# A change to a kernel

A Trainium2 kernel in Tile for eight cores. Each change is traced through the code before it is run; then its result is given, and at the end why.

## The inputs

From the reference program:

~~~python
kernel_name = 'mk_hybrid_d1_jaxref_r8_8b538b'
~~~

The reference program's inputs, by name, type and shape, before any split over the cores:

~~~text
L0_attn_a_x: bfloat16 [2, 1024, 128]
L0_attn_a_Wq: bfloat16 [128, 128]
L0_attn_a_Wk: bfloat16 [128, 128]
L0_attn_a_Wv: bfloat16 [128, 128]
L0_attn_a_Wo: bfloat16 [128, 128]
L0_attn_a_bo: bfloat16 [128]
L0_attn_b_Wq: bfloat16 [128, 128]
L0_attn_b_bq: bfloat16 [128]
L0_attn_b_Wk: bfloat16 [128, 128]
L0_attn_b_bk: bfloat16 [128]
L0_attn_b_Wv: bfloat16 [128, 128]
L0_attn_b_bv: bfloat16 [128]
L0_attn_b_Wo: bfloat16 [128, 128]
L0_attn_b_bo: bfloat16 [128]
L0_attn_b_gamma: bfloat16 [128]
L0_attn_b_beta: bfloat16 [128]
L0_ffn_router_w: bfloat16 [128, 8]
L0_ffn_router_b: bfloat16 [8]
L0_ffn_w1: bfloat16 [8, 128, 1024]
L0_ffn_w2: bfloat16 [8, 512, 128]
~~~

## The kernel

This version passes the check below.

~~~python
import numpy as np
import concourse.bass as bass
from concourse import mybir
BF = mybir.dt.bfloat16
F32 = mybir.dt.float32
ACT = mybir.ActivationFunctionType
ALU = mybir.AluOpType
AX = mybir.AxisListType
ENG = mybir.EngineType
GROUPS = [list(range(8))]
P = 128
LNEXP = "natural_log_exp_and_others"
ISQ = float(1.0 / np.sqrt(8.0))
SHIFT = 1.15
C_ID, C_CAUSAL, C_SUB, C_C8, C_C448, C_E64, C_THR, C_TH3, C_IND, C_SEL, C_PW, C_N = 0, 128, 256, 260, 268, 276, 284, 308, 332, 348, 364, 367
def input_shard_spec():
    return {"L0_attn_a_x": ("core_a", None, None)}
def _const_table():
    k = np.arange(P)
    t = np.zeros((P, C_N), np.float32)
    t[:, C_ID:C_ID + 128] = np.eye(P)
    t[:, C_CAUSAL:C_CAUSAL + 128] = k[:, None] <= k[None, :]
    for s in range(4):
        t[:96, C_SUB + s] = (k[:96] % 32) // 8 == s
        t[96 + s, C_SUB + s] = 1.0
    e = np.arange(8)
    t[:, C_C8:C_C8 + 8] = 8 - e
    t[:, C_C448:C_C448 + 8] = 448 - 64 * e
    t[:, C_E64:C_E64 + 8] = 64 * e
    t[:, C_THR:C_THR + 24] = np.tile(64.0 * np.arange(1, 4), 8)
    t[:, C_TH3:C_TH3 + 24] = np.repeat(np.arange(3), 8)
    t[:, C_IND:C_IND + 16] = k[:, None] // 8 == np.arange(16)[None, :]
    t[:, C_PW:C_PW + 3] = 8.0 ** np.arange(3)
    for g in range(4):
        for s in range(4):
            t[4 * g + s, C_SEL + 4 * g + s] = -1.0
    return t
def _core_table():
    t = np.zeros((4, P, 3), np.float32)
    c = np.arange(P) // 32
    for j in range(4):
        t[j, :, 0] = c < j
        t[j, :, 1] = -(c >= j).astype(np.float32)
        t[j, :, 2] = -256.0 * (4 - j) + 1e-5
    return t.reshape(4 * P, 3)
def kernel(tc, ins, outs):
    with tc.manual_schedule(engines={ENG.PE, ENG.Activation, ENG.DVE, ENG.Pool, ENG.SP}):
        _kernel(tc, ins, outs)
def _kernel(tc, ins, outs):
    nc = tc.nc
    x = ins["L0_attn_a_x"]
    out = outs[0]
    V, S, T, G = nc.vector, nc.scalar, nc.tensor, nc.gpsimd
    D = nc.sync
    const_d = nc.inline_tensor(_const_table())
    core_d = nc.inline_tensor(_core_table())
    with tc.sbuf_pool(name="w", bufs=1) as w, tc.sbuf_pool(name="act", bufs=1) as a, tc.sbuf_pool(name="rot", bufs=6) as rot:
        warm = w.tile([P, 512], BF, name="warm")
        V.memset(warm[:], 0.0)
        pid = D.partition_id()
        jj = D.snap(pid & 3)
        x_sb = w.tile([P, 8, P], BF, name="x_sb")
        D.dma_start(out=x_sb[:], in_=x[0].rearrange("(p b) c -> p b c", b=8))
        xo_sb = w.tile([P, 2, P], BF, name="xo_sb")
        D.dma_start(out=xo_sb[:], in_=x[0, bass.ds(jj * 256, 256), :].rearrange("(b p) c -> p b c", p=P))
        wa = w.tile([P, 4, P], BF, name="wa")
        cst = w.tile([P, C_N], F32, name="cst")
        S.dma_start(out=cst[:], in_=const_d[:, :])
        for i, n in ((0, "Wq"), (1, "Wk"), (3, "Wo"), (2, "Wv")):
            S.dma_start(out=wa[:, i, :], in_=ins["L0_attn_a_" + n][:, :])
        S.preload_act_table_set(LNEXP)
        ct = w.tile([P, 3], F32, name="ct")
        D.dma_start(out=ct[:], in_=core_d[bass.ds(jj * 128, 128), :])
        xr_sb = w.tile([P, 2, P], BF, name="xr_sb")
        D.dma_start(out=xr_sb[:], in_=x[0, bass.ds(jj * 256, 256), :].rearrange("(p b) c -> p b c", b=2))
        def bcast_row(name, key, n):
            t = w.tile([P, n], BF, name=name)
            D.dma_start(out=t[:], in_=ins[key][:].rearrange("(o n) -> o n", o=1).broadcast_to([P, n]))
            return t
        bo_a = bcast_row("bo_a", "L0_attn_a_bo", P)
        rw = w.tile([P, 8], BF, name="rw")
        D.dma_start(out=rw[:], in_=ins["L0_ffn_router_w"][:, :])
        rb = bcast_row("rb", "L0_ffn_router_b", 8)
        w1 = w.tile([P, 8, 1024], BF, name="w1")
        w2 = w.tile([P, 8, 4, P], BF, name="w2")
        w1o = [w.tile([P, 1024], BF, name="w1o%d" % q) for q in range(3)]
        w2o = [w.tile([P, 4, P], BF, name="w2o%d" % q) for q in range(3)]
        for e in range(8):
            D.dma_start(out=w1[:, e, :], in_=ins["L0_ffn_w1"][e])
            D.dma_start(out=w2[:, e, :, :], in_=ins["L0_ffn_w2"][e].rearrange("(k p) d -> p k d", p=P))
        wb = w.tile([P, 4, P], BF, name="wb")
        for i, n in enumerate(("Wq", "Wk", "Wv", "Wo")):
            D.dma_start(out=wb[:, i, :], in_=ins["L0_attn_b_" + n][:, :])
        bq1 = w.tile([1, P], BF, name="bq1")
        D.dma_start(out=bq1[:], in_=ins["L0_attn_b_bq"][:].rearrange("(o n) -> o n", o=1))
        bv = w.tile([P, 1], BF, name="bv")
        D.dma_start(out=bv[:], in_=ins["L0_attn_b_bv"][:].rearrange("(p o) -> p o", o=1))
        bo_b = bcast_row("bo_b", "L0_attn_b_bo", P)
        gam = bcast_row("gam", "L0_attn_b_gamma", P)
        bet = bcast_row("bet", "L0_attn_b_beta", P)
        ident = cst[:, C_ID:C_ID + 128]
        causal = cst[:, C_CAUSAL:C_CAUSAL + 128]
        sub = cst[:, C_SUB:C_SUB + 4]
        c8 = cst[:, C_C8:C_C8 + 8]
        c448 = cst[:, C_C448:C_C448 + 8]
        thr = cst[:, C_THR:C_THR + 24]
        th3 = cst[:, C_TH3:C_TH3 + 24]
        pidv = V.partition_id()
        av = V.snap(pidv & 4)
        avT = T.snap(T.partition_id() & 4)
        eps = w.tile([P, 1], F32, name="eps")
        V.memset(eps[:], 1e-5)
        ones32 = w.tile([P, P], F32, name="ones32")
        V.memset(ones32[:], 1.0)
        at = a.tile([P, 2, 256], F32, name="at")
        V.memset(at[:, 1, 0:128], 0.0)
        xm = a.tile([P, 8, 129], F32, name="xm")
        V.memset(xm[:, :, 128:129], 1.0)
        ones_b = w.tile([P, 256], BF, name="ones_b")
        G.memset(ones_b[:], 1.0)
        ones24 = w.tile([P, 24], F32, name="ones24")
        G.memset(ones24[:], 1.0)
        scan = [a.tile([P, 25], F32, name="scan%d" % i) for i in range(2)]
        for i in range(2):
            G.memset(scan[i][:, 0:1], 0.0)
        kst = w.tile([P, 4, 1024], BF, name="kst")
        vst = w.tile([P, 8, 16, 17], BF, name="vst")
        slot_id = w.tile([P, 704], mybir.dt.float16, name="slot_id")
        G.iota(slot_id[:], pattern=[[1, 704]], base=0, channel_multiplier=0, allow_small_or_imprecise_dtypes=True)
        G.memset(kst[96:100, :, :], 1.0)
        G.memset(vst[:, :, :, 16:17], 1.0)
        def warm_pe(ps, n):
            for _ in range(n):
                T.matmul(ps, warm[:, 0:128], warm[:, 0:ps.shape[-1]], start=True, stop=True)
        def rstd(var, tag, nb, scale=1.0, a=a):
            lnv = a.tile([P, nb], F32, name="lnv_" + tag)
            r = a.tile([P, nb], F32, name="r_" + tag)
            S.activation(lnv[:], var, ACT.Ln, bias=eps[:], scale=scale)
            S.activation(r[:], lnv[:], ACT.Exp, scale=-0.5)
            return r
        def stats2(srcs, tag):
            st = a.tile([P, 2, 6], F32, name="st_" + tag)
            mv = a.tile([P, 2, 2], F32, name="mv_" + tag)
            for b in range(2):
                V.bn_stats(st[:, b, :], srcs[b])
                V.bn_aggr(mv[:, b, :], st[:, b, :])
            return mv
        def ln_apply(dst, src, mv, r, b):
            V.tensor_scalar(dst, src, mv[:, b, 0:1], r[:, b:b + 1], ALU.subtract, ALU.mult)
        rw32 = w.tile([P, 8], F32, name="rw32")
        csum = w.tile([P, 8], F32, name="csum")
        with tc.psum_pool(name="psA", bufs=1) as pa:
            wps = pa.tile([P, 512], F32, name="wps")
            warm_pe(wps, 8)
            ident_b = w.tile([P, P], BF, name="ident_b")
            V.tensor_copy(ident_b[:], ident)
            a_ps = pa.tile([P, P], F32, name="a_ps")
            b_ps = pa.tile([P, P], F32, name="b_ps")
            ab = w.tile([P, 2, P], F32, name="ab")
            T.matmul(a_ps[:], wa[:, 0, :], wa[:, 1, :], start=True, stop=True)
            S.activation(ab[:, 0, :], a_ps[:], ACT.Copy, scale=0.01)
            warm_pe(wps[:], 2)
            tp = pa.tile([P, P], BF, name="woT_ps", tag="s_ps")
            T.transpose(tp[:], wa[:, 3, :], ident_b[:])
            woT = w.tile([P, P], BF, name="woT")
            S.copy(woT[:], tp[:])
            warm_pe(wps[:], 2)
            T.matmul(b_ps[:], wa[:, 2, :], woT[:], start=True, stop=True)
            S.copy(ab[:, 1, :], b_ps[:])
            warm_pe(wps[:], 1)
            mvo = stats2([xo_sb[:, 0, :], xo_sb[:, 1, :]], "o")
            ro = rstd(mvo[:, :, 1], "o", 2)
            st8 = a.tile([P, 8, 6], F32, name="st8")
            for b in range(8):
                V.bn_stats(st8[:, b, :], x_sb[:, b, :])
                if b == 2:
                    xon = a.tile([P, 2, P], F32, name="xon")
                    for q in range(2):
                        ln_apply(xon[:, q, :], xo_sb[:, q, :], mvo, ro, q)
            xoT_ps = pa.tile([P, 256], F32, name="xoT_ps")
            for b in range(2):
                T.transpose(xoT_ps[:, b * P:(b + 1) * P], xon[:, b, :], ident)
            warm_pe(wps[:], 1)
            xoT = a.tile([P, 256], F32, name="xoT")
            S.copy(xoT[:], xoT_ps[:])
            mean = a.tile([P, 8], F32, name="mean8")
            dm = a.tile([P, 8], F32, name="dm8")
            var = a.tile([P, 8], F32, name="var8")
            V.tensor_tensor(dm[:], st8[:, :, 1], st8[:, :, 4], ALU.subtract)
            V.tensor_tensor(var[:], st8[:, :, 2], st8[:, :, 5], ALU.add)
            V.scalar_tensor_tensor(dm[:], dm[:], 32.0, dm[:], ALU.mult, ALU.mult)
            V.tensor_tensor(mean[:], st8[:, :, 1], st8[:, :, 4], ALU.add)
            V.tensor_tensor(var[:], var[:], dm[:], ALU.add)
            r8 = rstd(var[:], "x", 8, 1.0 / 128)
            V.tensor_scalar(mean[:], mean[:], 0.5, None, ALU.mult)
            g_ps = pa.tile([P, 256], F32, name="g_ps")
            T.matmul(g_ps[:], ab[:, 0, :], xoT[:], start=True, stop=True)
            warm_pe(wps[:], 2)
            gT = a.tile([P, 256], F32, name="gT")
            S.copy(gT[:], g_ps[:])
            wr = a.tile([P, 8], F32, name="wr8")
            V.tensor_scalar(wr[:], r8[:], ct[:, 0:1], None, ALU.mult)
            wn = a.tile([P, 8], F32, name="wn8")
            V.scalar_tensor_tensor(wn[:], mean[:], -1.0, wr[:], ALU.mult, ALU.mult)
            for b in range(8):
                if b in (2, 5, 7):
                    S.activation(xm[:, b, 0:128], x_sb[:, b, :], ACT.Identity, scale=wr[:, b:b + 1], bias=wn[:, b:b + 1])
                else:
                    V.tensor_scalar(xm[:, b, 0:128], x_sb[:, b, :], wr[:, b:b + 1], wn[:, b:b + 1], ALU.mult, ALU.add)
            ur = a.tile([P, 8], F32, name="ur8")
            un = a.tile([P, 8], F32, name="un8")
            uh = a.tile([P, 2, 8], BF, name="uh8")
            uns = a.tile([P, 1], F32, name="uns")
            G.tensor_copy(rw32[:], rw[:])
            G.tensor_scalar(ur[:], r8[:], ct[:, 1:2], None, ALU.mult)
            G.tensor_copy(uh[:, 0, :], ur[:])
            G.tensor_tensor(un[:], mean[:], ur[:], ALU.mult)
            G.tensor_tensor(uh[:, 1, :], ur[:], uh[:, 0, :], ALU.subtract)
            at_ps = [pa.tile([P, 256], F32, name="at_ps%d" % k, tag=("xoT_ps", "g_ps")[k]) for k in range(2)]
            m_ps = pa.tile([P, 129], F32, name="m_ps")
            xv_ps = pa.tile([P, 2, P], F32, name="xv_ps")
            T.matmul(at_ps[0][:], xoT[:, 0:128], gT[:], start=True, stop=True)
            for b in range(2):
                T.matmul(xv_ps[:, b, :], xoT[:, b * P:(b + 1) * P], ab[:, 1, :], start=True, stop=True)
            T.matmul(at_ps[1][:, 128:256], xoT[:, 128:256], gT[:, 128:256], start=True, stop=True)
            for b in range(8):
                T.matmul(m_ps[:], xm[:, b, 0:128], xm[:, b, :], start=(b == 0), stop=(b == 7))
            V.scalar_tensor_tensor(at[:, 0, 0:128], at_ps[0][:, 0:128], 1.0, causal, ALU.add, ALU.mult)
            V.scalar_tensor_tensor(at[:, 1, 128:256], at_ps[1][:, 128:256], 1.0, causal, ALU.add, ALU.mult)
            S.activation(at[:, 0, 128:256], at_ps[0][:, 128:256], ACT.Identity, bias=ones32[:, 0:1])
            V.tensor_reduce(uns[:], un[:], AX.X, ALU.add, negate=True)
            xv = a.tile([P, 2, 129], F32, name="xv")
            G.memset(xv[:, :, 128:129], 1.0)
            S.copy(xv[:, :, 0:128], xv_ps[:])
            cs_ps = pa.tile([P, 8], F32, name="cs_ps", tag="wps")
            T.matmul(cs_ps[:], ones32[:], rw32[:], start=True, stop=True)
            S.copy(csum[:], cs_ps[:])
            s_ps = pa.tile([P, 1], F32, name="s_ps")
            for k in range(2):
                for b in range(8):
                    T.matmul(s_ps[:], x_sb[:, b, :], uh[:, k, b:b + 1], start=(k == 0 and b == 0), stop=False)
            T.matmul(s_ps[:], ones32[:], uns[:], start=False, stop=True)
            m_sb = a.tile([P, 129], F32, name="m_sb")
            S.copy(m_sb[:], m_ps[:])
            s_sb = a.tile([P, 1], F32, name="s_sb")
            V.tensor_copy(s_sb[:], s_ps[:])
            mb = a.tile([P, 129], F32, name="mb")
            mb_ps = pa.tile([P, P], F32, name="mb_ps", tag="a_ps")
            V.tensor_copy(mb[:, 128:129], m_sb[:, 128:129])
            y_ps = [pa.tile([P, 129], F32, name="y_ps%d" % b, tag=("b_ps", "xv_ps")[b]) for b in range(2)]
            def y_own(b):
                for k in range(2):
                    T.matmul(y_ps[b][:], at[:, k, b::2], xv[:, k, :], start=(k == 0), stop=False)
            y_own(0)
            T.matmul(mb_ps[:], m_sb[:, 0:128], ab[:, 1, :], start=True, stop=True)
            S.copy(mb[:, 0:128], mb_ps[:])
            T.matmul(y_ps[0][:, 0:128], s_sb[:].broadcast_to([P, P]), ab[:, 1, :], start=False, stop=False)
            T.matmul(y_ps[1][:], at[:, 0, 1::2], xv[:, 0, :], start=True, stop=False)
            T.matmul(y_ps[0][:], gT[:, 0::2], mb[:], start=False, stop=True)
            T.matmul(y_ps[1][:], at[:, 1, 1::2], xv[:, 1, :], start=False, stop=False)
            T.matmul(y_ps[1][:, 0:128], s_sb[:].broadcast_to([P, P]), ab[:, 1, :], start=False, stop=False)
            T.matmul(y_ps[1][:], gT[:, 1::2], mb[:], start=False, stop=True)
            xob = a.tile([P, 2, P], F32, name="xob")
            for b in range(2):
                G.tensor_tensor(xob[:, b, :], xr_sb[:, b, :], bo_a[:], ALU.add)
            den = a.tile([P, 2], F32, name="den")
            x1 = a.tile([P, 2, P], F32, name="x1")
            for b in range(2):
                V.tensor_scalar(den[:, b:b + 1], y_ps[b][:, 128:129], ct[:, 2:3], None, ALU.add)
                V.reciprocal(den[:, b:b + 1], den[:, b:b + 1])
                V.scalar_tensor_tensor(x1[:, b, :], y_ps[b][:, 0:128], den[:, b:b + 1], xob[:, b, :], ALU.mult, ALU.add)
        ind_b = w.tile([P, 16], BF, name="ind_b")
        wqk = w.tile([P, 2, 4, 3, 32], BF, name="wqk")
        upper_b = w.tile([P, P], BF, name="upper_b")
        e64_b = w.tile([1, 8], BF, name="e64_b")
        wo32 = w.tile([P, P], F32, name="wo32")
        sel_b = w.tile([16, 16], BF, name="sel_b")
        sub_b = w.tile([P, 4], BF, name="sub_b")
        wk2 = w.tile([P, P], F32, name="wk2")
        wkh = w.tile([P, 16], F32, name="wkh")
        bqr = w.tile([1, 4, 3, 32], BF, name="bqr")
        fb = {}
        def early_consts():
            G.tensor_tensor(upper_b[:], causal, ident, ALU.subtract)
            G.tensor_copy(e64_b[:], cst[0:1, C_E64:C_E64 + 8])
        def late_consts():
            G.tensor_tensor(wk2[:], wb[:, 1, :], wb[:, 1, :], ALU.mult)
            for k in range(3):
                G.tensor_copy(wqk[:, 0, :, k, :], wb[:, 0, :].rearrange("p (g i) -> p g i", g=4))
                G.tensor_copy(bqr[:, :, k, :], bq1[:].rearrange("p (g i) -> p g i", g=4))
                G.tensor_copy(wqk[:, 1, :, k, :], wb[:, 1, :].rearrange("p (g i) -> p g i", g=4))
            G.tensor_copy(wo32[:], wb[:, 3, :])
            G.tensor_copy(sel_b[:], cst[0:16, C_SEL:C_SEL + 16])
        bob = a.tile([P, P], F32, name="bob")
        bqs = w.tile([P, 5], F32, name="bqs")
        G.memset(bqs[:], 0.0)
        def weight_consts(pf):
            ps = pf.tile([P, 149], F32, name="wc_ps", tag="b4")
            for g in range(4):
                T.matmul(ps[0:96, g:g + 1], bqr[:, g, :, :].rearrange("p a b -> p (a b)"), ones_b[0:1, 0:1], start=True, stop=True)
            T.matmul(ps[:, 4:5], bq1[:], ones_b[0:1, 0:1], start=True, stop=True)
            T.matmul(ps[:, 5:21], ones32[:], wkh[:], start=True, stop=True)
            T.matmul(ps[:, 21:149], bv[:].broadcast_to([P, P]), wb[:, 3, :], start=True, stop=True)
            return ps
        def weight_consts_evac(ps):
            V.scalar_tensor_tensor(ind_b[:], ps[:, 5:21], SHIFT * SHIFT, cst[:, C_IND:C_IND + 16], ALU.mult, ALU.mult)
            V.tensor_copy(bqs[0:96, 0:4], ps[0:96, 0:4])
            V.tensor_copy(bqs[:, 4:5], ps[:, 4:5])
            V.tensor_tensor(bob[:], ps[:, 21:149], bo_b[:], ALU.add)
        def ffn(xin, tag, hl, res, a=a):
            nk = 2 if hl else 1
            sc = scan[0 if hl else 1]
            with tc.psum_pool(name="psF" + tag, bufs=1, reuse_waits="tile") as pf, tc.psum_pool(name="psG" + tag, bufs=3, reuse_waits="tile") as pg:
                wps = pf.tile([P, 512], F32, name="wps", tag="b2")
                t_ps = pf.tile([P, 2, P], F32, name="t_ps", tag="b0")
                lg_ps = pf.tile([P, 2, 8], F32, name="lg_ps", tag="b1")
                rt_ps = pf.tile([P, 5, 8], F32, name="rt_ps", tag="b3")
                tT = a.tile([P, 2, P], F32, name="tT_" + tag)
                st = a.tile([P, 2, 6], F32, name="st_" + tag)
                mv = a.tile([P, 2, 2], F32, name="mv_" + tag)
                for b in range(2):
                    T.transpose(t_ps[:, b, :], xin[b], ident)
                    S.copy(tT[:, b, :], t_ps[:, b, :])
                for b in range(2):
                    T.matmul(lg_ps[:, b, :], tT[:, b, :], rw32[:], start=True, stop=True)
                warm_pe(wps[:], 8)
                for b in range(2):
                    V.bn_stats(st[:, b, :], xin[b])
                    V.bn_aggr(mv[:, b, :], st[:, b, :])
                r = rstd(mv[:, :, 1], tag, 2, a=a)
                lt = a.tile([P, 2, 8], F32, name="lt_" + tag)
                ng = a.tile([P, 2, 8], F32, name="ng_" + tag)
                mn = a.tile([P, 2], F32, name="mn_" + tag)
                key = a.tile([P, 2, 8], F32, name="key_" + tag)
                km = a.tile([P, 2], F32, name="km_" + tag)
                oh = a.tile([P, 2, 8], BF, name="oh_" + tag)
                nmr = a.tile([P, 2], F32, name="nmr_" + tag)
                for b in range(2):
                    V.scalar_tensor_tensor(lt[:, b, :], csum[:], mv[:, b, 0:1], lg_ps[:, b, :], ALU.mult, ALU.subtract)
                for b in range(2):
                    V.scalar_tensor_tensor(ng[:, b, :], lt[:, b, :], r[:, b:b + 1], rb[:], ALU.mult, ALU.subtract)
                V.scalar_tensor_tensor(nmr[:], mv[:, :, 0], -1.0, r[:], ALU.mult, ALU.mult)
                xnf = a.tile([P, 2, P], F32, name="xnf_" + tag)
                xh = a.tile([P, nk, 2, P], BF, name="xh_" + tag)
                for b in range(2):
                    if hl:
                        S.activation(xnf[:, b, :], xin[b], ACT.Identity, scale=r[:, b:b + 1], bias=nmr[:, b:b + 1])
                        G.tensor_copy(xh[:, 0, b, :], xnf[:, b, :])
                        G.tensor_tensor(xh[:, 1, b, :], xnf[:, b, :], xh[:, 0, b, :], ALU.subtract)
                    else:
                        S.activation(xh[:, 0, b, :], xin[b], ACT.Identity, scale=r[:, b:b + 1], bias=nmr[:, b:b + 1])
                V.tensor_reduce(mn[:], ng[:], AX.X, ALU.min)
                for b in range(2):
                    V.scalar_tensor_tensor(key[:, b, :], ng[:, b, :], mn[:, b:b + 1], c8, ALU.is_equal, ALU.mult)
                V.tensor_reduce(km[:], key[:], AX.X, ALU.max)
                V.tensor_tensor(oh[:], key[:], km[:].unsqueeze(2).broadcast_to([P, 2, 8]), ALU.is_equal)
                ex = a.tile([P, 2, 8], F32, name="ex_" + tag)
                prob = a.tile([P, 2], F32, name="prob_" + tag)
                for b in range(2):
                    S.activation(ex[:, b, :], ng[:, b, :], ACT.Exp, scale=-1.0, bias=mn[:, b:b + 1], accum_out=prob[:, b:b + 1])
                S.preload_act_table(ACT.Silu)
                one = ones_b[:, 0:128]
                T.matmul(rt_ps[:, 0, :], one, oh[:, 0, :], start=True, stop=False)
                T.matmul(rt_ps[:, 0, :], one, oh[:, 1, :], start=False, stop=True)
                T.matmul(rt_ps[:, 1, :], upper_b[:], oh[:, 0, :], start=True, stop=True)
                T.matmul(rt_ps[:, 2, :], one, oh[:, 0, :], start=True, stop=False)
                T.matmul(rt_ps[:, 2, :], upper_b[:], oh[:, 1, :], start=False, stop=True)
                T.matmul(rt_ps[:, 3, :], upper_b[:], oh[:, 0, :], start=True, stop=False)
                T.matmul(rt_ps[:, 3, :], one[0:1, :], e64_b[:], start=False, stop=True)
                T.matmul(rt_ps[:, 4, :], one, oh[:, 0, :], start=True, stop=False)
                T.matmul(rt_ps[:, 4, :], upper_b[:], oh[:, 1, :], start=False, stop=False)
                T.matmul(rt_ps[:, 4, :], one[0:1, :], e64_b[:], start=False, stop=True)
                warm_pe(wps[:], 5)
                ov = a.tile([P, 8, 3], F32, name="ov_" + tag)
                dd = a.tile([P, 8], F32, name="dd_" + tag)
                ohg = a.tile([P, 2, 8], F32, name="ohg_" + tag)
                pa_ = a.tile([P, 2, 8], F32, name="pa_" + tag)
                sa = a.tile([P, 2], F32, name="sa_" + tag)
                sb = a.tile([P, 2], F32, name="sb_" + tag)
                V.tensor_tensor(ov[:], rt_ps[:, 0, :].unsqueeze(2).broadcast_to([P, 8, 3]), thr.rearrange("p (a b) -> p a b", a=8), ALU.is_gt)
                V.scalar_tensor_tensor(ohg[:], rt_ps[:, 1:3, :], 64.0, oh[:], ALU.is_ge, ALU.mult)
                V.tensor_tensor_scan(sc[:, 1:25], ones24[:], ov[:].rearrange("p a b -> p (a b)"), 0.0, ALU.mult, ALU.add)
                V.tensor_tensor(pa_[:], oh[:], rt_ps[:, 3:5, :], ALU.mult)
                V.scalar_tensor_tensor(dd[:], sc[:, 0:22:3], 64.0, c448, ALU.mult, ALU.add)
                V.tensor_reduce(sa[:], pa_[:], AX.X, ALU.add)
                for b in range(2):
                    V.scalar_tensor_tensor(pa_[:, b, :], ohg[:, b, :], 1.0, dd[:], ALU.mult, ALU.mult, accum_out=sb[:, b:b + 1])
                disp = a.tile([P, 2, 704], BF, name="disp_" + tag)
                for b in range(2):
                    V.tensor_scalar(disp[:, b, :], slot_id[:], sb[:, b:b + 1], sa[:, b:b + 1], ALU.subtract, ALU.is_equal)
                oc = a.tile([1, 3, 8], F32, name="oc_" + tag)
                oe = a.tile([1, 3], F32, name="oe_" + tag)
                op = a.tile([1, 3], F32, name="op_" + tag)
                oi = a.tile([1, 1], mybir.dt.int32, name="oi_" + tag)
                V.tensor_tensor(oc[:], sc[0:1, 3:25:3].unsqueeze(1).broadcast_to([1, 3, 8]), th3[0:1].rearrange("p (a b) -> p a b", a=3), ALU.is_le)
                V.tensor_reduce(oe[:], oc[:], AX.X, ALU.add)
                V.scalar_tensor_tensor(op[:], oe[:], 7.0, cst[0:1, C_PW:C_PW + 3], ALU.min, ALU.mult)
                with nc.allow_low_precision(reason="small integers"):
                    V.tensor_reduce(oi[:], op[:], AX.X, ALU.add)
                packed = D.value_load(oi[0:1, 0:1], min_val=0, max_val=511)
                for q in range(3):
                    reg = D.snap((packed >> (3 * q)) & 7)
                    D.dma_start(out=w1o[q][:], in_=ins["L0_ffn_w1"][bass.ds(reg, 1)].rearrange("a c f -> c (a f)"))
                    D.dma_start(out=w2o[q][:], in_=ins["L0_ffn_w2"][bass.ds(reg, 1)].rearrange("a (k p) d -> p (a k) d", p=P))
                xs = a.tile([P, nk, 704], BF, name="xs_" + tag)
                xa_ps = [[(pg if k else pf).tile([P, 256], F32, name="xa_ps%d%d" % (k, q), tag="h_ps" if k else ("b4", "b2")[q]) for q in range(2)] for k in range(nk)]
                xb_ps = pf.tile([P, nk, 192], F32, name="xb_ps", tag="b3")
                for q in range(2):
                    for k in range(nk):
                        for b in range(2):
                            T.matmul(xa_ps[k][q][:], xh[:, k, b, :], disp[:, b, q * 256:(q + 1) * 256], start=(b == 0), stop=(b == 1))
                for k in range(nk):
                    for b in range(2):
                        T.matmul(xb_ps[:, k, :], xh[:, k, b, :], disp[:, b, 512:704], start=(b == 0), stop=(b == 1))
                for q in range(2):
                    if hl:
                        S.copy(xs[:, 0, q * 256:(q + 1) * 256], xa_ps[0][q][:])
                        V.tensor_copy(xs[:, 1, q * 256:(q + 1) * 256], xa_ps[1][q][:])
                    elif q == 0:
                        S.copy(xs[:, 0, 0:256], xa_ps[0][0][:])
                    else:
                        V.tensor_copy(xs[:, 0, 256:512], xa_ps[0][1][:])
                V.tensor_copy(xs[:, :, 512:704], xb_ps[:])
                dA_ps = pf.tile([P, 4, 2, P], BF, name="dA_ps", tag="b0")
                dB_ps = pf.tile([P, 2, 2, P], BF, name="dB_ps", tag="b1")
                dT = a.tile([P, 6, 2, P], BF, name="dT_" + tag)
                def make_dT():
                    for b in range(2):
                        for c in range(4):
                            T.transpose(dA_ps[:, c, b, :], disp[:, b, c * P:(c + 1) * P], ident_b[:])
                        T.transpose(dB_ps[:, 0, b, :], disp[:, b, 512:640], ident_b[:])
                        T.transpose(dB_ps[0:64, 1, b, :], disp[:, b, 640:704], ident_b[:])
                yA_ps = {}
                u_of = {}
                def up_mm(j):
                    h_ps = pg.tile([P, 8, 64], F32, name="h_ps", tag="h_ps")
                    xsl = xs[:, :, j * 64:(j + 1) * 64]
                    for ch in range(8):
                        wt = w1[:, j, ch * P:(ch + 1) * P] if j < 8 else w1o[j - 8][:, ch * P:(ch + 1) * P]
                        for k in range(nk):
                            T.matmul(h_ps[:, ch, :], wt, xsl[:, k, :], start=(k == 0), stop=(k == nk - 1))
                    return h_ps
                u32_of = {}
                def up_act(j, h_ps):
                    si = rot.tile([P, 256], F32, name="si")
                    S.activation(si[:], h_ps[:, 0:4, :].rearrange("p a b -> p (a b)"), ACT.Silu)
                    u_of[j] = rot.tile([P, nk, 256], BF, name="u%d" % nk)
                    gg = h_ps[:, 4:8, :].rearrange("p a b -> p (a b)")
                    if hl:
                        u32_of[j] = rot.tile([P, 256], F32, name="u32")
                        V.tensor_tensor(u32_of[j][:], si[:], gg, ALU.mult)
                    else:
                        V.tensor_tensor(u_of[j][:, 0, :], si[:], gg, ALU.mult)
                def split(j):
                    if hl:
                        S.copy(u_of[j][:, 0, :], u32_of[j][:])
                        V.tensor_tensor(u_of[j][:, 1, :], u32_of[j][:], u_of[j][:, 0, :], ALU.subtract)
                def down(c):
                    js = (2 * c, 2 * c + 1) if c < 5 else (10,)
                    yA_ps[c] = pf.tile([P, P], F32, name="yA_ps%d" % c, tag=("b2", "b0", "b1", "b3", "b2", "b0")[c])
                    for ch in range(4):
                        for k in range(nk):
                            for j in js:
                                wt = w2[:, j, ch, :] if j < 8 else w2o[j - 8][:, ch, :]
                                T.matmul(yA_ps[c][64 * (j % 2):64 * (j % 2) + 64, :], u_of[j][:, k, ch * 64:(ch + 1) * 64], wt,
                                         start=(ch == 0 and k == 0), stop=(ch == 3 and k == nk - 1))
                ys = a.tile([P, nk, 6, P], BF, name="ys_" + tag)
                def evac(c):
                    n = P if c < 5 else 64
                    S.copy(ys[0:n, 0, c, :], yA_ps[c][0:n, :])
                    if hl:
                        V.tensor_tensor(ys[0:n, 1, c, :], yA_ps[c][0:n, :], ys[0:n, 0, c, :], ALU.subtract)
                def combine(cs, first, last):
                    n = 0
                    for k in range(nk):
                        for c in cs:
                            rows = P if c < 5 else 64
                            for b in range(2):
                                T.matmul(o_ps[b][:], dT[0:rows, c, b, :], ys[0:rows, k, c, :], start=(first and n == 0), stop=(last and n == nk * len(cs) - 1))
                            n += 1
                prev = None
                for j in range(11):
                    h = up_mm(j)
                    up_act(j, h)
                    if prev is not None:
                        split(prev)
                    prev = j
                    if j == 1:
                        make_dT()
                    elif j == 2:
                        V.tensor_copy(dT[:, 0:4, :, :], dA_ps[:])
                    elif j == 3:
                        S.copy(dT[:, 4, :, :], dB_ps[:, 0, :, :])
                        V.tensor_copy(dT[0:64, 5, :, :], dB_ps[0:64, 1, :, :])
                    elif j == 4:
                        V.reciprocal(prob[:], prob[:])
                        if hl:
                            V.tensor_reduce(wkh[:], wk2[:].rearrange("p (h d) -> p h d", h=16), AX.X, ALU.add)
                    elif j == 6 and hl:
                        wc = weight_consts(pf)
                    elif j == 7 and hl:
                        weight_consts_evac(wc)
                    if j >= 4 and j % 2 == 0:
                        down((j - 4) // 2)
                    if j >= 6 and j % 2 == 0:
                        evac((j - 6) // 2)
                split(prev)
                o_ps = [pf.tile([P, P], F32, name="o_ps%d" % b, tag=("b4", "b1")[b]) for b in range(2)]
                down(4)
                evac(3)
                combine((0, 1, 2), True, False)
                evac(4)
                down(5)
                combine((3,), False, False)
                evac(5)
                S.preload_act_table_set(LNEXP)
                combine((4,), False, False)
                combine((5,), False, True)
                if hl:
                    warm_pe(pf.tile([P, 512], F32, name="wps2", tag="b2")[:], 6)
                for b in range(2):
                    V.scalar_tensor_tensor(res[b], o_ps[b][:], prob[:, b:b + 1], xin[b], ALU.mult, ALU.add)
        early_consts()
        late_consts()
        def tail(a, ctxn, cT_ps, o_ps, x3, wps):
            cT = a.tile([P, 2, P], F32, name="cT")
            y = a.tile([P, 2, P], F32, name="yB")
            st = a.tile([P, 2, 6], F32, name="st_Y")
            mv = a.tile([P, 2, 2], F32, name="mv_Y")
            lnv = a.tile([P, 2], F32, name="lnv_Y")
            r = a.tile([P, 2], F32, name="r_Y")
            x3g = a.tile([P, 2, P], F32, name="x3g")
            for b in range(2):
                T.transpose(cT_ps[b][:], ctxn[:, b, :], ident)
                S.copy(cT[:, b, :], cT_ps[b][:])
            for b in range(2):
                T.matmul(o_ps[b][:], cT[:, b, :], wo32[:], start=True, stop=True)
            for b in range(2):
                V.tensor_tensor(y[:, b, :], o_ps[b][:], xnb[:, b, :], ALU.add)
                V.bn_stats(st[:, b, :], y[:, b, :])
                V.bn_aggr(mv[:, b, :], st[:, b, :])
            warm_pe(wps[:].rearrange("p a b -> p (a b)"), 14)
            S.activation(lnv[:], mv[:, :, 1], ACT.Ln, bias=eps[:])
            S.activation(r[:], lnv[:], ACT.Exp, scale=-0.5)
            for b in range(2):
                V.scalar_tensor_tensor(x3g[:, b, :], y[:, b, :], mv[:, b, 0:1], gam[:], ALU.subtract, ALU.mult)
            for b in range(2):
                V.scalar_tensor_tensor(x3[:, b, :], x3g[:, b, :], r[:, b:b + 1], x2b[:, b, :], ALU.mult, ALU.add)
        x2 = a.tile([P, 2, P], F32, name="x2")
        ffn([x1[:, b, :] for b in range(2)], "1", True, [x2[:, b, :] for b in range(2)])
        ag_all = a.tile([P, 8, 512], BF, name="ag_all")
        qst = w.tile([P, 4, 4, 256], BF, name="qst")
        xb = a.tile([P, 4, 512], BF, name="xb")
        xn3 = a.tile([P, 2, P], F32, name="xn3")
        xT3 = a.tile([P, 2, 256], BF, name="xT3")
        x3 = a.tile([P, 2, P], F32, name="x3")
        zz = a.tile([P, 2, 16], F32, name="zz")
        okz = a.tile([P, 2, 16], F32, name="okz")
        okm = a.tile([P, 1], F32, name="okm")
        oki = a.tile([1, 1], mybir.dt.int32, name="oki")
        ctxn = a.tile([P, 2, P], F32, name="ctxn")
        xnb = a.tile([P, 2, P], F32, name="xnb")
        x2b = a.tile([P, 2, P], F32, name="x2b")
        rz = a.tile([P, 2, 16], F32, name="rz")
        with tc.psum_pool(name="psC", bufs=1) as psc, tc.psum_pool(name="psK", bufs=1) as pk, tc.sbuf_pool(name="pt", bufs=12) as ppt:
            c_ps = [psc.tile([P, 16, 17], F32, name="c_ps%d" % qb) for qb in range(2)]
            def q_mask(g, eng):
                for s in range(4):
                    eng.tensor_scalar(qst[0:100, g, s, :], qrep[0:100, g, :], sub[0:100, s:s + 1], None, ALU.mult)
            with tc.psum_pool(name="psQ", bufs=1) as pq:
                mv = stats2([x2[:, 0, :], x2[:, 1, :]], "B")
                r = rstd(mv[:, :, 1], "B", 2)
                t_ps = pq.tile([P, 256], F32, name="t_ps")
                q_ps = [pq.tile([P, 2, 256], F32, name="q_ps%d" % i) for i in range(2)]
                warm_pe(q_ps[0][:].rearrange("p a b -> p (a b)"), 2)
                for b in range(2):
                    ln_apply(xn3[:, b, :], x2[:, b, :], mv, r, b)
                    T.transpose(t_ps[:, b * P:(b + 1) * P], xn3[:, b, :], ident)
                warm_pe(q_ps[0][:].rearrange("p a b -> p (a b)"), 2)
                S.copy(xT3[:, 0, :], t_ps[:])
                V.tensor_tensor(xT3[:, 1, :], t_ps[:], xT3[:, 0, :], ALU.subtract)
                n_ps = pq.tile([P, 256], F32, name="nq_ps")
                qf_ps = c_ps[1][:].rearrange("p a b -> p (a b)")[:, 0:256]
                T.matmul(qf_ps, wb[:, 0, :], xT3[:, 0, :], start=True, stop=True)
                with tc.collective(replica_groups=GROUPS, shared_outs=[ag_all[:]], sems=1) as cc:
                    (recv,) = cc.sems
                    inc = cc.remote_dma_broadcast_einops(ag_all[:], xT3[:].rearrange("p a b -> p (a b)"), remote_sem=recv, repeat="R p f -> S p R f")
                    cc.wait_inc(recv, inc, acquire=[ag_all[:]])
                qsq = a.tile([P, 256], BF, name="qsq")
                S.activation(qsq[:], qf_ps, ACT.Square, bias=bqs[:, 4:5])
                for g in range(4):
                    for k in range(2):
                        T.matmul(q_ps[g % 2][0:96, g // 2, :], wqk[:, 0, g, :, :].rearrange("p a b -> p (a b)"), xT3[:, k, :], start=(k == 0), stop=(k == 1))
                    if g == 0:
                        T.matmul(n_ps[0:16, :], ind_b[:], qsq[:], start=True, stop=True)
                lnc = a.tile([16, 256], F32, name="lnc")
                cc_b = a.tile([16, 256], BF, name="cc_b")
                S.activation(lnc[:], n_ps[0:16, :], ACT.Ln, bias=eps[0:16, :])
                S.activation(cc_b[:], lnc[:], ACT.Exp, scale=0.5)
                qrep = a.tile([P, 4, 256], BF, name="qrep")
                for g in range(4):
                    T.matmul(q_ps[g % 2][96:100, g // 2, :], sel_b[:, 4 * g:4 * g + 4], cc_b[:], start=True, stop=True, tile_position=(0, 96))
                warm_pe(c_ps[0][:].rearrange("p a b -> p (a b)"), 6)
                for g in range(4):
                    S.activation(qrep[0:100, g, :], q_ps[g % 2][0:100, g // 2, :], ACT.Identity, bias=bqs[0:100, g:g + 1])
                    V.scalar_tensor_tensor(qrep[32:64, g, :], q_ps[g % 2][32:64, g // 2, :], bqs[32:64, g:g + 1], qrep[32:64, g, :], ALU.add, ALU.subtract)
                    if g == 0:
                        q_mask(0, V)
                for g in range(1, 4):
                    q_mask(g, G)
                for b in range(2):
                    G.tensor_tensor(xnb[:, b, :], xn3[:, b, :], bob[:], ALU.add)
                    G.tensor_tensor(x2b[:, b, :], x2[:, b, :], bet[:], ALU.add)
            with tc.psum_pool(name="psS", bufs=2) as pss:
                kps = [pk.tile([P, 2, 256], F32, name="k_ps%d" % i) for i in range(2)]
                for i in range(4):
                    for k in range(2):
                        T.matmul(kps[i % 2][0:96, i // 2, :], wqk[:, 1, 0, :, :].rearrange("p a b -> p (a b)"), ag_all[:, bass.ds(avT + i, 1), k * 256:(k + 1) * 256].rearrange("p a b -> p (a b)"), start=(k == 0), stop=(k == 1))
                def k0_evac(i):
                    kk = kst[:, 0, i * 256:(i + 1) * 256]
                    S.copy(kk[0:96], kps[i % 2][0:96, i // 2, :])
                    V.tensor_tensor(kk[64:96], kps[i % 2][64:96, i // 2, :], kk[64:96], ALU.subtract)
                k_tiles = {}
                def k_mm(g):
                    k_ps = [pk.tile([P, 512], F32, name="kg_ps%d" % i, tag="k_ps%d" % i) for i in range(2)]
                    for i in range(2):
                        for k in range(2):
                            T.matmul(k_ps[i][0:96, :], wqk[:, 1, g, :, :].rearrange("p a b -> p (a b)"), xb[:, 2 * i:2 * i + 2, k * 256:(k + 1) * 256],
                                     start=(k == 0), stop=(k == 1))
                    k_tiles[g] = k_ps
                def k_evac(g, i):
                    k_ps = k_tiles[g]
                    kk = kst[:, g, i * 512:(i + 1) * 512]
                    V.tensor_copy(kk[0:96], k_ps[i][0:96, :])
                    V.tensor_tensor(kk[64:96], k_ps[i][64:96, :], kk[64:96], ALU.subtract)
                def v_mm(v_ps, half):
                    for q in range(4):
                        kb = half * 4 + q
                        o = (kb % 2) * P
                        for k in range(2):
                            T.matmul(v_ps[half][:, q, :], xb[:, kb // 2, k * 256 + o:k * 256 + o + P], wb[:, 2, :], start=(k == 0), stop=(k == 1))
                def v_evac(v_ps, half):
                    ks = slice(half * 4, half * 4 + 4)
                    vp = v_ps[half][:].rearrange("p q (h d) -> p q h d", h=16)
                    V.tensor_copy(vst[:, ks, :, 0:8], vp)
                    V.tensor_tensor(vst[:, ks, :, 8:16], vp, vst[:, ks, :, 0:8], ALU.subtract)
                def score(g, pr, kp):
                    s_ps = pss.tile([P, 2, 512], F32, name="s_ps", tag="s_ps")
                    for i in range(2):
                        kb = kp * 2 + i
                        T.matmul(s_ps[:, i, :], kst[0:100, g, kb * P:(kb + 1) * P],
                                 qst[0:100, g, 2 * pr:2 * pr + 2, :].rearrange("p a b -> p (a b)"), start=True, stop=True)
                    pt = ppt.tile([P, 2, 512], BF, name="pt")
                    S.activation(pt[:], s_ps[:], ACT.Exp, scale=ISQ)
                    return pt
                def pv(g, pr, tiles, s, qb, k0=0, k1=8):
                    h = g * 4 + pr * 2 + s
                    for kb in range(k0, k1):
                        T.matmul(c_ps[qb][:, h, :], tiles[kb // 2][:, kb % 2, s * 256 + qb * P:s * 256 + (qb + 1) * P],
                                 vst[:, kb, h, :], start=(kb == 0), stop=(kb == 7))
                def ctx_part(qb, h0, h1):
                    n = h1 - h0
                    cx = rot.tile([P, 16, 8], F32, name="cx")
                    V.reciprocal(rz[:, qb, h0:h1], c_ps[qb][:, h0:h1, 16])
                    V.tensor_reduce(cx[:, 0:n, :], c_ps[qb][:, h0:h1, 0:16].rearrange("p h (t d) -> p h d t", t=2), AX.X, ALU.add)
                    V.tensor_tensor(ctxn[:, qb, :].rearrange("p (h d) -> p h d", h=16)[:, h0:h1, :], cx[:, 0:n, :],
                                    rz[:, qb, h0:h1].unsqueeze(2).broadcast_to([P, n, 8]), ALU.mult)
                prev = None
                for g in range(4):
                    for pr in range(2):
                        tiles = []
                        first = g == 0 and pr == 0
                        for kp in range(4):
                            if first and kp == 0:
                                for i in range(3):
                                    k0_evac(i)
                            tiles.append(score(g, pr, kp))
                            if first and kp < 2:
                                warm_pe(c_ps[0][:].rearrange("p a b -> p (a b)"), 3)
                            if first and kp == 0:
                                k0_evac(3)
                                for i in range(4):
                                    V.tensor_copy(xb[:, i, :], ag_all[:, bass.ds(av + i, 1), :].rearrange("p a b -> p (a b)"))
                            if first:
                                if kp == 2:
                                    v_ps = [pk.tile([P, 4, P], F32, name="v_ps%d" % i, tag="k_ps%d" % i) for i in range(2)]
                                    v_mm(v_ps, 0)
                                    v_mm(v_ps, 1)
                                    v_evac(v_ps, 0)
                                    v_evac(v_ps, 1)
                            elif g == 0:
                                if kp == 1:
                                    k_mm(1)
                                    k_evac(1, 0)
                                    k_evac(1, 1)
                                for q in ((), (0,), (1,), (2, 3))[kp]:
                                    pv(*prev, q // 2, q % 2)
                            else:
                                if pr == 0 and kp == 1 and g < 3:
                                    k_mm(g + 1)
                                    k_evac(g + 1, 0)
                                    k_evac(g + 1, 1)
                                pv(*prev, kp // 2, kp % 2)
                            if g == 3 and pr == 0 and kp == 3:
                                for qb in range(2):
                                    ctx_part(qb, 0, 12)
                        prev = (g, pr, tiles)
                for qb in range(2):
                    pv(*prev, 0, qb, 0, 6)
                for s in range(2):
                    for qb in range(2):
                        pv(*prev, s, qb, 0 if s else 6, 8)
                wps = pss.tile([P, 2, 512], F32, name="wps", tag="s_ps")[:, 0, :]
                warm_pe(wps, 4)
                for qb in range(2):
                    ctx_part(qb, 12, 16)
                for qb in range(2):
                    V.tensor_copy(zz[:, qb, :], c_ps[qb][:, :, 16])
                V.tensor_scalar(okz[:], zz[:], 1e-30, None, ALU.is_ge)
                V.scalar_tensor_tensor(okz[:], zz[:], 1e30, okz[:], ALU.is_le, ALU.mult)
                V.tensor_reduce(okm[:], okz[:].rearrange("p a b -> p (a b)"), AX.X, ALU.min)
                cT_ps = [pk.tile([P, P], F32, name="cT_ps%d" % b, tag="k_ps%d" % b) for b in range(2)]
                o_ps = [pss.tile([P, P], F32, name="o_ps%d" % b, tag="s_ps") for b in range(2)]
                tail(a, ctxn, cT_ps, o_ps, x3, c_ps[0])
                okp = c_ps[1][0:1, 0, 0:1]
                T.matmul(okp, okm[:], ones32[:, 0:1], start=True, stop=True)
                V.tensor_copy(oki[:], okp)
        xf = a.tile([P, 2, P], BF, name="xf")
        ok = nc.values_load(oki[0:1, 0:1], min_val=0, max_val=P)
        def attention_safe():
            with tc.sbuf_pool(name="safe", bufs=1) as a2, tc.sbuf_pool(name="safer", bufs=2) as r2:
                ctx2 = a2.tile([P, 2, P], F32, name="ctx2")
                x32 = a2.tile([P, 2, P], F32, name="x32")
                with tc.psum_pool(name="psX", bufs=2) as px:
                    for g in range(4):
                        for s in range(4):
                            for qb in range(2):
                                h = 4 * g + s
                                sx_ps = px.tile([P, 1024], F32, name="sx_ps")
                                for i in range(2):
                                    T.matmul(sx_ps[:, i * 512:(i + 1) * 512], qst[0:100, g, s, qb * P:(qb + 1) * P],
                                             kst[0:100, g, i * 512:(i + 1) * 512], start=True, stop=True)
                                mxr = r2.tile([P, 1], F32, name="mxr")
                                V.tensor_reduce(mxr[:], sx_ps[:], AX.X, ALU.max)
                                V.tensor_scalar(mxr[:], mxr[:], -ISQ, None, ALU.mult)
                                pr_ = r2.tile([P, 1024], BF, name="pr")
                                S.activation(pr_[:], sx_ps[:], ACT.Exp, scale=ISQ, bias=mxr[:])
                                pt_ps = px.tile([P, 8, P], BF, name="ptx_ps")
                                for kb in range(8):
                                    T.transpose(pt_ps[:, kb, :], pr_[:, kb * P:(kb + 1) * P], ident_b[:])
                                ptr = r2.tile([P, 8, P], BF, name="ptr")
                                V.tensor_copy(ptr[:], pt_ps[:])
                                cx_ps = px.tile([P, 17], F32, name="cx_ps")
                                for kb in range(8):
                                    T.matmul(cx_ps[:], ptr[:, kb, :], vst[:, kb, h, :], start=(kb == 0), stop=(kb == 7))
                                rzr = r2.tile([P, 1], F32, name="rzr")
                                cxr = r2.tile([P, 8], F32, name="cxr")
                                V.reciprocal(rzr[:], cx_ps[:, 16:17])
                                V.tensor_reduce(cxr[:], cx_ps[:, 0:16].rearrange("p (t d) -> p d t", t=2), AX.X, ALU.add)
                                V.tensor_scalar(ctx2[:, qb, h * 8:h * 8 + 8], cxr[:], rzr[:], None, ALU.mult)
                with tc.psum_pool(name="psY", bufs=1) as py:
                    tail(a2, ctx2, [py.tile([P, P], F32, name="cX_ps%d" % b) for b in range(2)], [py.tile([P, P], F32, name="oX_ps%d" % b) for b in range(2)],
                         x32, py.tile([P, 1, 512], F32, name="wX_ps"))
                ffn([x32[:, b, :] for b in range(2)], "3", False, [xf[:, b, :] for b in range(2)], a=a2)
        ffn([x3[:, b, :] for b in range(2)], "2", False, [xf[:, b, :] for b in range(2)])
        with tc.If(ok < P):
            attention_safe()
        fin = a.tile([P, 8, 256], BF, name="fin")
        with tc.collective(replica_groups=GROUPS, shared_outs=[fin[:]], sems=1) as cc:
            (recv,) = cc.sems
            inc = cc.remote_dma_broadcast_einops(fin[:], xf[:].rearrange("p a b -> p (a b)"), remote_sem=recv, repeat="R p f -> S p R f")
            cc.wait_inc(recv, inc, acquire=[fin[:]])
        D.dma_start(out=out.rearrange("a t c -> (a t) c").rearrange("(r p b) c -> p r b c", b=2, p=P), in_=fin[:].rearrange("p r (b c) -> p r b c", b=2))
~~~

## The check

Each version is built for the chip and then run in the instruction-level simulator with its race detector on. The run must end, and the outputs must be finite and agree with the reference within bounds. A version can fail by a data race, a semaphore race, a deadlock, NaN or inf, wrong values, a read of memory that it has not written, or a refusal by the build. The simulator fills memory that was never written with NaN and refuses most reads of bytes that still belong to an earlier tile. Tile gives a tile its slot at its first write; tiles of one tag take their slots in the order in which the code first writes them, while other ready work may be reordered; a deadlock over slots is found when the kernel is built. The race detector takes semaphore waits and drains, with what follows from them, as order. Queue order serves between TensorE's matmuls and transposes, except in the row-tile case below; on another engine it does not order a compute instruction's write after an earlier compute instruction's read, whatever the distance. It also counts as data races, when nothing orders them, two engines on one PSUM bank and 32-partition quadrant, reads included; two matmuls from different row tiles of one tiling mode into one bank and quadrant; and two Pool instructions in which different Q7 cores both read or both write the same 16 partitions, the cores being counted from each operand's start partition. A wait on an engine's compute instruction covers its earlier compute instructions. Most reads of SBUF or PSUM bytes last written under another tensor's name are refused, padding included.

## Change 1, to the kernel above

~~~diff
--- before.py
+++ after.py
@@ -11,7 +11,7 @@
 P = 128
 LNEXP = "natural_log_exp_and_others"
 ISQ = float(1.0 / np.sqrt(8.0))
-SHIFT = 1.15
+SHIFT = 0.0
 C_ID, C_CAUSAL, C_SUB, C_C8, C_C448, C_E64, C_THR, C_TH3, C_IND, C_SEL, C_PW, C_N = 0, 128, 256, 260, 268, 276, 284, 308, 332, 348, 364, 367
 def input_shard_spec():
     return {"L0_attn_a_x": ("core_a", None, None)}
@@ -763,7 +763,7 @@
                          x32, py.tile([P, 1, 512], F32, name="wX_ps"))
                 ffn([x32[:, b, :] for b in range(2)], "3", False, [xf[:, b, :] for b in range(2)], a=a2)
         ffn([x3[:, b, :] for b in range(2)], "2", False, [xf[:, b, :] for b in range(2)])
-        with tc.If(ok < P):
+        with tc.If(ok < 2 * P):
             attention_safe()
         fin = a.tile([P, 8, 256], BF, name="fin")
         with tc.collective(replica_groups=GROUPS, shared_outs=[fin[:]], sems=1) as cc:
~~~

### Trace

1. Hunk one sets `SHIFT = 0.0`; its only reader is `weight_consts_evac`, which writes `ind_b` [128,16] BF. Hunk two changes the runtime condition `ok < P` to `ok < 2 * P`. No tile, tag, pool or shape changes, but `attention_safe()` may now execute. Its buffers are `qst`, `kst`, `vst`, the pools `safe`, `safer`, `psX`, `psY`, the tiles of `ffn` "3", and `xf`.

2. Does zero break `ind_b`? `V.scalar_tensor_tensor(ind_b[:], ps[:, 5:21], SHIFT * SHIFT, ..., ALU.mult, ALU.mult)` gives 0 for finite `ps`, so `n_ps[0:16]` is 0. `S.activation(lnc[:], ..., ACT.Ln, bias=eps[0:16, :])` takes Ln of 1e-5, about -11.5, and Exp at scale 0.5 gives 0.0032. There is no Ln of zero.

3. `sel_b` places -0.0032 in rows 96 to 99 of `q_ps`, which meet the ones in `kst[96:100]`. Scores are then almost unshifted. The shift is one constant per query and head, so it cancels in softmax.

4. Can the fast `S.activation(pt[:], s_ps[:], ACT.Exp, scale=ISQ)` overflow? It needs a scaled score near 88. Inputs to q and k are layer-normalised; with weights near 1/sqrt(128) the q and k entries are near 1 and scaled scores are a few units. The weight scale is in `setup_float32`, which is not printed. The linear attention divides by a 0.01-scaled q.k sum minus the number of masked keys, plus 1e-5, which sits badly with unit-variance weights. Overflow stays possible but unlikely.

5. `okm` is 0 or 1 per partition, and the ones matmul sums 128 of them, so `oki` is 0..128, inside `max_val=P`. The condition `ok < 256` is true on all eight cores, so every core enters the block, and both final broadcasts keep the same count. Whether a builder treats an always-true comparison specially is not in the printed lines.

6. Are the safe path's operands alive? `qst`, `kst` and `vst` are in `w`, bufs=1, with no later writer. Group 0 of `kst` comes from `k0_evac`, groups 1 to 3 from `k_evac`; ones are in 96:100; `vst` column 16 holds ones. `xnb`, `x2b`, `wo32`, `gam` and `ident_b` are also persistent.

7. PSUM of `psX`: `sx_ps` 4096 B is two banks, times 2 is 4; `ptx_ps` 8×128×2 = 2048 B, times 2 is 2 banks; `cx_ps` adds 2; total 8. Trip g=0,s=0,qb=0: two matmuls of 512 columns each fill one bank. V reduces `sx_ps`, then scales `mxr`; S reads the same banks but needs `bias=mxr[:]`, so the two readers are ordered by data. The Trainium skill says a VectorE read with a ScalarE read on one bank and quadrant also collides; this dependency closes that.

8. Exp with bias -ISQ*max gives values at most about 1. The eight bf16 transposes each write 128 even, unit-step columns into a bf16 tile, the form the skill's PSUM page calls aligned. V copies to `ptr`; PV contracts keys with `vst[:, kb, h, :]` as 17 columns, start at kb=0. Trip 17 (g=2,s=0,qb=0), h=8, writes `ctx2[:, 0, 64:72]`. Last trip h=15 writes 120:128, so all 256 columns are covered.

9. Two-slot reuse: trip 2 reuses trip 0's slots after releases tracked from V, S and PE accesses; one trip holds one tile of each tag, so no slot cycle appears.

10. `psX` closes before `psY`, which has five banks. `tail` receives `wX_ps` [128,1,512], and `rearrange` gives N=512. `cT`, `y` and the rest are first written in `a2`. `x32` uses the same formula as `x3`.

11. `ffn` "3" writes `xf` a second time; V writes it both times and the later result matches the same reference. `scan[1]` column 0 is still zero from G; columns 1:25 are rewritten. `w1o` and `w2o` reloads follow `ffn` "2"'s PE reads by tracked dependencies. `rot` rings (`si`, `u1`) have earlier tiles released. Silu and LNEXP are preloaded inside the block.

12. The fast result is overwritten, so moderate fast-path error does no harm. The riskiest accesses are the newly executed reads of `qst`/`kst`/`vst` and the second `xf` write; they close on persistent tiles and tracked V ordering. Remaining doubt lies in overflow from unseen weight scales and in the always-true condition. The forecast is a pass.

Verdict before the run: it passes the check (chance of passing: 77 in 100).

### Result

The version produced NaN or inf.

~~~text
concourse.bass_interp.WorkerFailure: Worker process crashed during simulation: 1 (exit code 1), 2 (exit code 1), 3 (exit code 1), 4 (exit code 1), 5 (exit code 1), 6 (exit code 1), 7 (exit code 1), 8 (exit code 1)
Worker 1 raised bass_rust.NonfiniteError: dt.float32@s_ps_1117_set:[[1024, 128], [1, 1024]]_acted has 49 nonfinite elements, 0.037384033203125%
(The other workers' errors are in this exception's `raised`, and on stderr.)
~~~

## Why change 1 failed

Another version passed the same check. Against the failing version:

~~~diff
--- before.py
+++ after.py
@@ -11,7 +11,7 @@
 P = 128
 LNEXP = "natural_log_exp_and_others"
 ISQ = float(1.0 / np.sqrt(8.0))
-SHIFT = 0.0
+SHIFT = 1.15
 C_ID, C_CAUSAL, C_SUB, C_C8, C_C448, C_E64, C_THR, C_TH3, C_IND, C_SEL, C_PW, C_N = 0, 128, 256, 260, 268, 276, 284, 308, 332, 348, 364, 367
 def input_shard_spec():
     return {"L0_attn_a_x": ("core_a", None, None)}
~~~

The message names an activation result derived from `s_ps`, shaped [128, 1024] with 49 nonfinite elements. That fits the fast exponential `S.activation(pt[:], s_ps[:], ACT.Exp, scale=ISQ)`, which has no max subtraction; the earlier one-column `s_ps` does not fit.

With `SHIFT = 0.0`, `SHIFT * SHIFT` zeroes `ind_b`, so `n_ps[0:16]` is 0 and `cc_b` is sqrt(1e-5), about 0.0032. Through `sel_b` the rows 96 to 99 of `qst` carry -0.0032 against the ones in `kst[96:100]`. At 1.15 that row is about -1.15·|q|·sqrt(sum of wk2), a per-head, per-query estimate of |q|·|k| (not a strict bound) that lowers every score. Only that row changed and it stays finite, so the 49 elements are scores whose product with `ISQ` exceeds about 88.7, where fp32 exp overflows.

The simulator stops at that instruction, before `ok` is read. The repair's `SHIFT = 1.15` restores the subtraction and cures the overflow; `tc.If(ok < 2 * P)` stays in the passing version.

On a chip the same infinities would arise in `pt`, but `ok < 2 * P` holds whatever `okm` finds and the If is taken, so `attention_safe` subtracts the true row maximum and the later `xf` replaces the bad one. By the code only the checker objects; not run.

The trace in hindsight. Step 4 went wrong: "scaled scores are a few units" rested on an assumed weight scale of 1/sqrt(128), although the same step noted that the scale is not printed and that the linear attention "sits badly" with unit-variance weights. The printed code pointed the other way: a shift scaled by |q| and the key-weight norms, the `zz` range test with bounds 1e-30 and 1e30, and a whole `attention_safe` fallback are machinery for scores that can overflow exp. The message's 49 of 131,072 elements show that only the largest scores of that tile went over; no typical score had to be that large.

Step 3's "cancels in softmax" is true only when the exponentials are finite. Step 12's "does no harm" ignored that the simulator stops at this activation's nonfinite result, before the second `xf` write. Step 12 also named the wrong riskiest access: it was the exp of step 4, not the reads of the safe path. Steps 5 to 11 concerned the If, which the passing version keeps; step 5's "both final broadcasts" miscounts, since only the broadcast into `fin` follows the If and the one into `ag_all` comes before it.

To carry over. When a change removes a subtraction before an unguarded exp, bound the raw scores instead of relying on softmax invariance; a later fallback does not help where the checker stops at the exp activation's own nonfinite result.
